# A change to a kernel

A Trainium2 kernel in raw Bass. Each change is traced through the code before it is run; then its result is given, and at the end why.

## The inputs

The reference program's inputs, by name, type and shape:

~~~text
x: float32 [8, 100, 512]
ctx_1024: float32 [8, 722, 512]
L0_xattn_Wq: float32 [512, 512]
L0_xattn_bq: float32 [512]
L0_xattn_Wk: float32 [512, 512]
L0_xattn_bk: float32 [512]
L0_xattn_Wv: float32 [512, 512]
L0_xattn_bv: float32 [512]
L0_xattn_Wo: float32 [512, 512]
L0_xattn_bo: float32 [512]
L0_ffn_theta: float32 [512, 512]
L0_ffn_phi: float32 [512, 512]
L0_ffn_theta_noise: float32 [512, 512]
L0_ffn_phi_noise: float32 [512, 512]
~~~

## The kernel

This version passes the check below.

~~~python
from contextlib import ExitStack
import concourse.bass as bass
from concourse import mybir
F32 = mybir.dt.float32
BF16 = mybir.dt.bfloat16
I32 = mybir.dt.int32
ALU = mybir.AluOpType
ACT = mybir.ActivationFunctionType
AX = mybir.AxisListType.X
P = 128
TWO_PI = 6.283185307179586
TWO_PI_HI = 6.28125
TWO_PI_LO = TWO_PI - TWO_PI_HI
ROUND = 1.5 * 2.0 ** 23
PI_BELOW = 3.1415925
LN_EPS = 1e-5
SUM_TOL = 1e-5
TOP = 40
PIECES = 12
NEWTON_MAX = 28
LOWEST = -3.0e38
class Ring:
    def __init__(self, per_pass):
        self.n, self.per_pass, self.passes = 0, per_pass, 0
    def take(self):
        n = self.n
        self.n += 1
        return n % 2, n, n + self.passes * self.per_pass if self.per_pass else n
def build_kernel(nc, x, ctx_in, Wq, bq, Wk, bk, Wv, bv, Wo, bo, theta, phi, theta_noise, phi_noise, out):
    B, L, D = x.shape
    N = ctx_in.shape[1]
    H = 16
    DH = D // H
    DC = D // P
    G = H // DC
    NC = -(-N // P)
    LAST = N - (NC - 1) * P
    HALF = N // 2
    TH = NC // 2 * L
    SCALE = float(DH) ** -0.5
    NCAND = 8 * PIECES
    cuts = [N * i // PIECES for i in range(PIECES + 1)]
    USES = H + 1 + NC // 2 + 1 + 1 + NC // 2 + 1 + DC
    assert D == DC * P and H == DC * G and N == 2 * HALF and NC % 2 == 0 and USES % 2 == 0
    es = ExitStack()
    with es:
        def sb(name, shape, dt=F32):
            return es.enter_context(nc.sbuf_tensor(name, shape, dt))
        def sem(name):
            return es.enter_context(nc.semaphore(name))
        wq, wk, wv, wo = (sb(n, [P, DC, D]) for n in ("wq", "wk", "wv", "wo"))
        wcos, wsin = sb("wcos", [P, DC, D]), sb("wsin", [P, DC, D])
        ctx_nat = sb("ctx_nat", [P, NC, D])
        ctxT = sb("ctxT", [P, DC, NC * P])
        kT = sb("kT", [P, DC, N])
        v = sb("v", [P, NC, D])
        S = sb("S", [P, H, NC * P])
        pT = sb("pT", [P, G, NC * L])
        qz = sb("qz", [P, DC, G, L])
        q_raw = sb("q_raw", [P, DC, L])
        aT = sb("aT", [P, DC, L])
        xT, x2T = sb("xT", [P, DC, L]), sb("x2T", [P, DC, L])
        ident = sb("ident", [P, P])
        ones = sb("ones", [P, 1])
        bk_c, bq_c, bv_c = sb("bk_c", [P, DC]), sb("bq_c", [P, DC]), sb("bv_c", [P, DC])
        bo_b = sb("bo_b", [L, D])
        xq, xr, xn, x1, x2n, att = (sb(n, [L, D]) for n in ("xq", "xr", "xn", "x1", "x2n", "att"))
        sq = sb("sq", [L, 2, D])
        cand = sb("cand", [L, G, NCAND])
        top = sb("top", [L, G, TOP])
        topz, csum, gk = (sb(n, [L, G, TOP]) for n in ("topz", "csum", "gk"))
        chain0, inv_k = sb("chain0", [L, G, TOP]), sb("inv_k", [L, G, TOP])
        g_max = sb("g_max", [L, G])
        neg_tau = sb("neg_tau", [L, H])
        row_sum = sb("row_sum", [L, H])
        flag = sb("flag", [L, G])
        flag_i = sb("flag_i", [1, G], I32)
        again = sb("again", [P, 32])
        againT = sb("againT", [P, 32])
        again_m = sb("again_m", [P, 1])
        again_i = sb("again_i", [P, 1], I32)
        count, inv_count, total, delta = (sb(n, [L, 1]) for n in ("count", "inv_count", "total", "delta"))
        eps_t = sb("eps_t", [L, 1])
        eps_c = eps_t[:, :]
        scratch = sb("scratch", [L, N], BF16)
        st1, mv1, sd1 = sb("st1", [L, 6]), sb("mv1", [L, 2]), sb("sd1", [L, 2])
        st2, mv2, sd2 = sb("st2", [L, 6]), sb("mv2", [L, 2]), sb("sd2", [L, 2])
        work = es.enter_context(nc.psum_tensor("work", [P, 2, 2, 512], F32))
        tps = es.enter_context(nc.psum_tensor("tps", [P, 2, 512], F32))
        mix_bank = es.enter_context(nc.psum_tensor("mix_bank", [P, 512], F32))
        flag_bank = es.enter_context(nc.psum_tensor("flag_bank", [P, 512], F32))
        mix_ps, flag_ps = mix_bank[:, 0:L], flag_bank[0:1, 0:G]
        in_ctx, in_xq, in_xr = sem("in_ctx"), sem("in_xq"), sem("in_xr")
        in_wk, in_wq, in_wv, in_wo = sem("in_wk"), sem("in_wq"), sem("in_wv"), sem("in_wo")
        in_bias, in_angle = sem("in_bias"), sem("in_angle")
        stored, store_seen = sem("stored"), sem("store_seen")
        pad_zero, ident0, const_ready, bq_scaled = (sem("pad_zero"), sem("ident0"), sem("const_ready"), sem("bq_scaled"))
        dve_const, angle_step = sem("dve_const"), sem("angle_step")
        angle_ready, ffn_w = sem("angle_ready"), sem("ffn_w")
        work_full = sem("work_full")
        xT_ready, q_raw_ready, qz_ready = (sem(n) for n in ("xT_ready", "q_raw_ready", "qz_ready"))
        ctxT_ready, k_ready, v_ready = sem("ctxT_ready"), sem("k_ready"), sem("v_ready")
        s_ready, tau_ready, relu_done = sem("s_ready"), sem("tau_ready"), sem("relu_done")
        flag_ready, flag_sum, verified = sem("flag_ready"), sem("flag_sum"), sem("verified")
        pT_full, pT_ready, mix_full, mix_read = (sem(n) for n in ("pT_full", "pT_ready", "mix_full", "mix_read"))
        att_ready, x1_ready, res_ready = (sem(n) for n in ("att_ready", "x1_ready", "res_ready"))
        find, tau_step, check_step, fix = sem("find"), sem("tau_step"), sem("check_step"), sem("fix")
        scores_seen = sem("scores_seen")
        ln1_stat, ln1_sd, ln1_step, xn_ready = (sem(n) for n in ("ln1_stat", "ln1_sd", "ln1_step", "xn_ready"))
        ln2_stat, ln2_sd, ln2_step, x2n_ready = (sem(n) for n in ("ln2_stat", "ln2_sd", "ln2_step", "x2n_ready"))
        x2T_ready, sq_ready, sqsum_ready, root_ready, y_ready = (
            sem(n) for n in ("x2T_ready", "sq_ready", "sqsum_ready", "root_ready", "y_ready"))
        block = es.enter_context(nc.Block())
        def passes(eng, one_pass, ring=None):
            one_pass(0, True, False)
            if ring:
                ring.passes = 0
                start = ring.n
            with eng.Fori(1, B - 1) as b:
                if ring:
                    ring.passes = b - 1
                one_pass(b, False, False)
            if ring:
                ring.passes = 0
                assert ring.n - start == ring.per_pass
                ring.n = start + (B - 2) * ring.per_pass
            one_pass(B - 1, False, True)
        @block.sync
        def _(sp):
            def load_ctx(b):
                sp.wait_ge(ctxT_ready, NC // 2 * b)
                src = ctx_in[bass.ds(b, 1), :, :]
                sp.dma_start(ctx_nat[:, 0:NC - 1, :],
                             src[:, 0:(NC - 1) * P, :].rearrange("a (c p) d -> p (a c) d", p=P)).then_inc(in_ctx, 16)
                sp.dma_start(ctx_nat[0:LAST, NC - 1, :],
                             src[:, (NC - 1) * P:N, :].rearrange("a p d -> p (a d)")).then_inc(in_ctx, 16)
            def load_x(buf, b, done):
                sp.dma_start(buf[:, :], x[bass.ds(b, 1), :, :].rearrange("a l d -> l (a d)")).then_inc(done, 16)
            def weight(dst, src, done):
                sp.dma_start(dst, src.rearrange("(c p) n -> p c n", p=P)).then_inc(done, 16)
            load_x(xq, 0, in_xq)
            sp.wait_ge(pad_zero, 1)
            load_ctx(0)
            for dst, src in ((bq_c, bq), (bk_c, bk), (bv_c, bv)):
                sp.dma_start(dst[:, :], src.rearrange("(m p) -> p m", p=P),
                             allow_slow_non_contiguous=True).then_inc(in_bias, 16)
            sp.dma_start(bo_b[:, :], bo.rearrange("(a n) -> a n", a=1).broadcast_to([L, D])).then_inc(in_bias, 16)
            weight(wq[:, :, :], Wq, in_wq)
            weight(wk[:, :, :], Wk, in_wk)
            weight(wcos[:, :, :], theta, in_angle)
            weight(v[:, 0:DC, :], theta_noise, in_angle)
            weight(wsin[:, :, :], phi, in_angle)
            weight(wo[:, :, :], Wo, in_wo)
            weight(wv[:, :, :], Wv, in_wv)
            sp.wait_ge(angle_step, 1)
            weight(v[:, 0:DC, :], phi_noise, in_angle)
            def one_pass(b, first, last):
                if not last:
                    sp.wait_ge(xn_ready, b + 1)
                    load_x(xq, b + 1, in_xq)
                if first:
                    load_x(xr, 0, in_xr)
                else:
                    sp.wait_ge(x1_ready, b)
                    load_x(xr, b, in_xr)
                if not last:
                    load_ctx(b + 1)
                if not first:
                    store(b - 1)
                    sp.wait_ge(stored, 16 * b)
                    sp.sem_inc(store_seen, 1)
            def store(b):
                sp.wait_ge(y_ready, b + 1)
                sp.dma_start(out[bass.ds(b, 1), :, :].rearrange("a l d -> l (a d)"), att[:, :]).then_inc(stored, 16)
            passes(sp, one_pass)
            store(B - 1)
            sp.wait_ge(stored, 16 * B)
        @block.gpsimd
        def _(pool):
            pool.memset(ctx_nat[64:P, NC - 1, :], 0.0).then_inc(pad_zero, 1)
            pool.wait_ge(pad_zero, 1)
            pool.memset(S[:, :, N:NC * P], 0.0).then_inc(pad_zero, 1)
            pool.wait_ge(pad_zero, 2)
            pool.memset(ident[:, :], 0.0).then_inc(ident0, 1)
            pool.wait_ge(ident0, 1)
            pool.affine_select(out=ident[:, :], in_=ident[:, :], compare_op=ALU.not_equal, fill=1.0,
                               base=0, pattern=[[-1, P]], channel_multiplier=1).then_inc(const_ready, 1)
            pool.wait_ge(const_ready, 1)
            pool.memset(ones[:, :], 1.0).then_inc(const_ready, 1)
            pool.wait_ge(const_ready, 2)
            pool.memset(qz[:, :, :, :], 0.0).then_inc(const_ready, 1)
            pool.wait_ge(const_ready, 3)
            pool.wait_ge(in_bias, 64)
            pool.tensor_scalar(bq_c[:, :], bq_c[:, :], SCALE, None, ALU.mult).then_inc(bq_scaled, 1)
            pool.wait_ge(bq_scaled, 1)
            def pad_q(b):
                pool.wait_ge(q_raw_ready, b + 1)
                for j in range(G):
                    r = slice(DH * j, DH * (j + 1))
                    pool.tensor_tensor(qz[r, :, j, :], q_raw[r, :, :],
                                       bq_c[r, :].rearrange("p (m a) -> p m a", a=1).broadcast_to([DH, DC, L]),
                                       ALU.add).then_inc(qz_ready, 1)
                    pool.wait_ge(qz_ready, G * b + j + 1)
            def residual(b):
                pool.wait_ge(in_xr, 16 * (b + 1))
                pool.tensor_tensor(xr[:, :], xr[:, :], bo_b[:, :], ALU.add).then_inc(res_ready, 1)
                pool.wait_ge(res_ready, b + 1)
            pad_q(0)
            def one_pass(b, first, last):
                if not first:
                    pass
                if not last:
                    residual(b)
                    pad_q(b + 1)
                else:
                    residual(b)
            passes(pool, one_pass)
        @block.tensor
        def _(pe):
            ring = Ring(USES)
            def take():
                return work[:, ring.take()[0], :, :]
            def transpose_x(src, psum):
                for c in range(DC):
                    last = nc.tensor.transpose(psum[:, c * L:(c + 1) * L], src[:, c * P:(c + 1) * P], ident[0:L, 0:L])
                return last
            def project(psum, lhs, w):
                for c in range(DC):
                    last = nc.tensor.matmul(psum, lhs(c), w(c), start=(c == 0), stop=(c == DC - 1))
                return last
            def q_of(b):
                pe.wait_ge(xT_ready, b + 1)
                pe.wait_ge(v_ready, NC // 2 * b)
                buf = take()
                for m in range(DC):
                    last = project(buf[:, 0, m * L:(m + 1) * L],
                                   lambda c: wq[:, c, m * P:(m + 1) * P], lambda c: xT[:, c, :])
                last.then_inc(work_full, 1)
            def transpose_ctx(b, x2T_before):
                pe.wait_ge(in_ctx, 32 * (b + 1))
                for i in range(NC // 2):
                    if i == 0:
                        pe.wait_ge(x2T_ready, x2T_before)
                    elif i == 1:
                        pe.wait_ge(q_raw_ready, b + 1)
                    else:
                        pe.wait_ge(ctxT_ready, NC // 2 * b + i - 1)
                    buf = take()
                    for j in range(2):
                        for c in range(DC):
                            last = nc.tensor.transpose(buf[:, j, c * P:(c + 1) * P],
                                                       ctx_nat[:, 2 * i + j, c * P:(c + 1) * P], ident[:, :])
                    last.then_inc(work_full, 1)
            def k_of(b, m, squares_before):
                if m == 0:
                    pe.wait_ge(ctxT_ready, NC // 2 * (b + 1))
                elif m == 1:
                    pe.wait_ge(sq_ready, squares_before)
                else:
                    pe.wait_ge(k_ready, DC * b + m - 1)
                buf = take()
                for half in range(2):
                    last = project(buf[:, half, 0:HALF], lambda c: wk[:, c, m * P:(m + 1) * P],
                                   lambda c: ctxT[:, c, half * HALF:(half + 1) * HALF])
                last.then_inc(work_full, 1)
            def v_of(b, i, first, last_pass):
                if i == 0:
                    pe.wait_ge(s_ready, H * (b + 1))
                elif i == 1:
                    if not first:
                        pe.wait_ge(att_ready, b)
                    if not last_pass:
                        pe.wait_ge(xT_ready, b + 2)
                else:
                    pe.wait_ge(v_ready, NC // 2 * b + i - 1)
                buf = take()
                for j in range(2):
                    kc = 2 * i + j
                    last = project(buf[:, j, :], lambda c: ctxT[:, c, kc * P:(kc + 1) * P], lambda c: wv[:, c, :])
                last.then_inc(work_full, 1)
            def scores(b, h):
                if h == 0:
                    pe.wait_ge(k_ready, DC * (b + 1))
                elif h >= 2:
                    pe.wait_ge(s_ready, H * b + h - 1)
                buf = take()
                for half in range(2):
                    last = nc.tensor.matmul(buf[0:L, half, 0:HALF], qz[:, h // G, h % G, :],
                                            kT[:, h // G, half * HALF:(half + 1) * HALF], start=True, stop=True)
                last.then_inc(work_full, 1)
            def transpose_p(b, g):
                pe.wait_ge(verified, DC * b + g + 1)
                for i in range(2 * G):
                    h, half = G * g + i // 2, i % 2
                    if i >= 2:
                        pe.wait_ge(pT_ready, 2 * H * b + 2 * G * g + i - 1)
                    for c in range(NC // 2):
                        kc = half * NC // 2 + c
                        last = nc.tensor.transpose(tps[:, half, c * L:(c + 1) * L],
                                                   S[0:L, h, kc * P:(kc + 1) * P], ident[0:L, 0:L])
                    last.then_inc(pT_full, 1)
            def mix(b, g):
                pe.wait_ge(pT_ready, 2 * (H * b + G * (g + 1)))
                if g == 0:
                    pe.wait_ge(v_ready, NC // 2 * (b + 1))
                else:
                    pe.wait_ge(mix_read, DC * b + g)
                for kc in range(NC):
                    for j in range(G):
                        h = G * g + j
                        last = nc.tensor.matmul(mix_ps[DH * j:DH * (j + 1), :], v[:, kc, DH * h:DH * (h + 1)],
                                                pT[:, j, kc * L:(kc + 1) * L],
                                                start=(kc == 0), stop=(kc == NC - 1))
                last.then_inc(mix_full, 1)
            def sum_flags(b, g):
                pe.wait_ge(flag_ready, DC * b + g + 1)
                nc.tensor.matmul(flag_ps, ones[0:L, :], flag[:, :], start=True, stop=True).then_inc(flag_sum, 1)
            def o_of(b, buf):
                pe.wait_ge(mix_read, DC * (b + 1))
                return project(buf[0:L, 0, :], lambda c: aT[:, c, :], lambda c: wo[:, c, :])
            def xT_of(b, buf):
                pe.wait_ge(xn_ready, b + 1)
                return transpose_x(xn, buf[:, 1, :])
            def x2T_of(b, sem_before, value):
                pe.wait_ge(sem_before, value)
                pe.wait_ge(x2n_ready, b + 1)
                transpose_x(x2n, take()[:, 0, :]).then_inc(work_full, 1)
            def ffn_of(b, sem_before, value):
                pe.wait_ge(sem_before, value)
                pe.wait_ge(x2T_ready, b + 1)
                buf = take()
                project(buf[0:L, 0, :], lambda c: x2T[:, c, :], lambda c: wcos[:, c, :])
                project(buf[0:L, 1, :], lambda c: x2T[:, c, :], lambda c: wsin[:, c, :]).then_inc(work_full, 1)
            pe.wait_ge(const_ready, 3)
            xT_of(0, take()).then_inc(work_full, 1)
            pe.wait_ge(in_wq, 16)
            q_of(0)
            transpose_ctx(0, 0)
            pe.wait_ge(in_wk, 16)
            for m in range(DC):
                k_of(0, m, 0)
            pe.wait_ge(in_wo, 16)
            pe.wait_ge(in_wv, 16)
            def one_pass(b, first, last):
                pe.wait_ge(qz_ready, G * (b + 1))
                for g in range(DC):
                    if not first:
                        transpose_p(b - 1, g)
                        if g == 0:
                            sum_flags(b - 1, DC - 1)
                        mix(b - 1, g)
                    for j in range(G):
                        scores(b, G * g + j)
                pe.wait_ge(s_ready, H * (b + 1) - 1)
                buf = take()
                if not first:
                    end = o_of(b - 1, buf)
                if not last:
                    end = xT_of(b + 1, buf)
                end.then_inc(work_full, 1)
                for i in range(NC // 2):
                    v_of(b, i, first, last)
                sum_flags(b, 0)
                if not first:
                    x2T_of(b - 1, v_ready, NC // 2 * b + 2)
                if not last:
                    q_of(b + 1)
                sum_flags(b, 1)
                if not last:
                    transpose_ctx(b + 1, 0 if first else b)
                if not first:
                    pe.wait_ge(ffn_w, 2)
                    if last:
                        ffn_of(b - 1, v_ready, NC // 2 * (b + 1))
                    else:
                        ffn_of(b - 1, ctxT_ready, NC // 2 * (b + 1) + 2)
                if not last:
                    k_of(b + 1, 0, 0)
                    k_of(b + 1, 1, 0 if first else b)
                sum_flags(b, 2)
                if not last:
                    k_of(b + 1, 2, 0)
                    k_of(b + 1, 3, 0)
            passes(pe, one_pass, ring)
            b = B - 1
            for g in range(DC):
                transpose_p(b, g)
                if g == 0:
                    sum_flags(b, DC - 1)
                mix(b, g)
            pe.wait_ge(x2T_ready, b)
            o_of(b, take()).then_inc(work_full, 1)
            x2T_of(b, sq_ready, b)
            ffn_of(b, att_ready, b + 1)
        @block.scalar
        def _(act):
            ring = Ring(USES)
            def empty():
                slot, n, count_now = ring.take()
                act.wait_ge(work_full, count_now + 1)
                return work[:, slot, :, :]
            def copy(dst, src, **kw):
                return nc.scalar.activation(dst, src, ACT.Copy, **kw)
            def q_of(b):
                copy(q_raw[:, :, :], empty()[:, 0, 0:DC * L].rearrange("p (m l) -> p m l", m=DC),
                     scale=SCALE).then_inc(q_raw_ready, 1)
            def ctxT_of(b, i):
                dst = ctxT[:, :, 2 * i * P:2 * (i + 1) * P].rearrange("p c (j k) -> p j c k", j=2)
                src = empty()
                for j in range(2):
                    last = copy(dst[:, j, :, :], src[:, j, :].rearrange("p (c k) -> p c k", c=DC))
                last.then_inc(ctxT_ready, 1)
            def k_of(b, m):
                nc.scalar.activation(kT[:, m, :].rearrange("p (a n) -> p a n", a=2), empty()[:, :, 0:HALF],
                                     ACT.Identity, bias=bk_c[:, m:m + 1]).then_inc(k_ready, 1)
            def v_of(b, i):
                copy(v[:, 2 * i:2 * i + 2, :], empty()[:, :, :]).then_inc(v_ready, 1)
            def s_of(b, h):
                copy(S[0:L, h, 0:N].rearrange("p (a n) -> p a n", a=2),
                     empty()[0:L, :, 0:HALF]).then_inc(s_ready, 1)
            def relu(b, h):
                if h % G == 0:
                    act.wait_ge(tau_ready, DC * b + h // G + 1)
                nc.scalar.activation(S[0:L, h, 0:N], S[0:L, h, 0:N], ACT.Relu, bias=neg_tau[:, h:h + 1],
                                     accum_out=row_sum[:, h:h + 1]).then_inc(relu_done, 1)
            def pT_of(b, g):
                if g > 0:
                    act.wait_ge(mix_full, DC * b + g)
                for i in range(2 * G):
                    act.wait_ge(pT_full, 2 * H * b + 2 * G * g + i + 1)
                    copy(pT[:, i // 2, i % 2 * TH:(i % 2 + 1) * TH], tps[:, i % 2, 0:TH]).then_inc(pT_ready, 1)
            def mix_of(b, g):
                act.wait_ge(mix_full, DC * b + g + 1)
                nc.scalar.activation(aT[:, g, :], mix_ps, ACT.Identity, bias=bv_c[:, g:g + 1]).then_inc(mix_read, 1)
            def ln_sd(b, mv, sd, stat, done):
                act.wait_ge(stat, b + 1)
                nc.scalar.activation(sd[:, 0:1], mv[:, 1:2], ACT.Sqrt, bias=eps_c).then_inc(done, 1)
            def squares(b):
                nc.scalar.activation(sq[:, :, :], empty()[0:L, :, :], ACT.Square).then_inc(sq_ready, 1)
            def root(b):
                act.wait_ge(sqsum_ready, b + 1)
                nc.scalar.activation(sq[:, 0, :], sq[:, 1, :], ACT.Sqrt).then_inc(root_ready, 1)
            def x2T_of(b):
                copy(x2T[:, :, :], empty()[:, 0, 0:DC * L].rearrange("p (m l) -> p m l", m=DC))\
                    .then_inc(x2T_ready, 1)
            def sines(i, buf):
                act.wait_ge(angle_ready, i + 1)
                nc.scalar.activation(buf[:, :, :], buf[:, :, :], ACT.Sin).then_inc(ffn_w, 1)
            act.wait_ge(dve_const, 3)
            ln_sd(0, mv1, sd1, ln1_stat, ln1_sd)
            copy(xT[:, :, :], empty()[:, 1, 0:DC * L].rearrange("p (m l) -> p m l", m=DC))\
                .then_inc(xT_ready, 1)
            q_of(0)
            for i in range(NC // 2):
                ctxT_of(0, i)
            act.wait_ge(in_bias, 64)
            for m in range(DC):
                k_of(0, m)
            def one_pass(b, first, last):
                for g in range(DC):
                    if not first:
                        pT_of(b - 1, g)
                        mix_of(b - 1, g)
                    for j in range(G):
                        s_of(b, G * g + j)
                        if g == DC - 1:
                            relu(b, j)
                    if g == 1 and not last:
                        ln_sd(b + 1, mv1, sd1, ln1_stat, ln1_sd)
                src = empty()
                if not first:
                    if last:
                        act.wait_ge(stored, 16 * (b - 1))
                    copy(att[:, :], src[0:L, 0, :]).then_inc(att_ready, 1)
                if not last:
                    copy(xT[:, :, :], src[:, 1, 0:DC * L].rearrange("p (m l) -> p m l", m=DC)).then_inc(xT_ready, 1)
                relu(b, G)
                if first:
                    act.wait_ge(angle_step, 9)
                v_of(b, 0)
                relu(b, G + 1)
                v_of(b, 1)
                if first:
                    sines(0, wcos)
                    sines(1, wsin)
                else:
                    ln_sd(b - 1, mv2, sd2, ln2_stat, ln2_sd)
                relu(b, G + 2)
                v_of(b, 2)
                relu(b, G + 3)
                if not first:
                    x2T_of(b - 1)
                relu(b, 2 * G)
                if not last:
                    q_of(b + 1)
                relu(b, 2 * G + 1)
                if not last:
                    ctxT_of(b + 1, 0)
                relu(b, 2 * G + 2)
                if not last:
                    ctxT_of(b + 1, 1)
                relu(b, 2 * G + 3)
                if not last:
                    ctxT_of(b + 1, 2)
                if not first:
                    squares(b - 1)
                for m in range(DC):
                    if not last:
                        k_of(b + 1, m)
                    relu(b, 3 * G + m)
                    if m == 1 and not first:
                        root(b - 1)
            passes(act, one_pass, ring)
            b = B - 1
            for g in range(DC):
                pT_of(b, g)
                mix_of(b, g)
            act.wait_ge(stored, 16 * (B - 1))
            copy(att[:, :], empty()[0:L, 0, :]).then_inc(att_ready, 1)
            ln_sd(b, mv2, sd2, ln2_stat, ln2_sd)
            x2T_of(b)
            squares(b)
            root(b)
        @block.vector
        def _(dve):
            FIND = G + G * (2 * TOP // 8 - 1)
            def layer_norm(b, src, in_wait, stats, mv, sd, dst, stat, sd_done, step, done):
                dve.sem_clear(step)
                in_wait()
                nc.vector.bn_stats(stats[:, :], src[:, :]).then_inc(step, 1)
                dve.wait_ge(step, 1)
                nc.vector.bn_aggr(mv[:, :], stats[:, :]).then_inc(stat, 1)
                dve.wait_ge(sd_done, b + 1)
                nc.vector.reciprocal(sd[:, 1:2], sd[:, 0:1]).then_inc(step, 1)
                dve.wait_ge(step, 2)
                nc.vector.tensor_scalar(dst[:, :], src[:, :], mv[:, 0:1], sd[:, 1:2],
                                        ALU.subtract, ALU.mult).then_inc(done, 1)
            def ln1(b):
                layer_norm(b, xq, lambda: dve.wait_ge(in_xq, 16 * (b + 1)), st1, mv1, sd1, xn,
                           ln1_stat, ln1_sd, ln1_step, xn_ready)
            def thresholds(b, g):
                base = step = 0
                dve.wait_ge(s_ready, H * b + G * (g + 1))
                dve.sem_inc(scores_seen, 1)
                dve.sem_clear(find)
                dve.sem_clear(tau_step)
                for j in range(G):
                    h = G * g + j
                    for i in range(PIECES):
                        last = nc.vector.max(cand[:, j, 8 * i:8 * i + 8], S[0:L, h, cuts[i]:cuts[i + 1]])
                    last.then_inc(find, 1)
                n = G
                for r in range(TOP // 8):
                    for j in range(G):
                        dve.wait_ge(find, base + n - G + j + 1)
                        nc.vector.max(top[:, j, 8 * r:8 * r + 8], cand[:, j, :]).then_inc(find, 1)
                    n += G
                    if r < TOP // 8 - 1:
                        for j in range(G):
                            dve.wait_ge(find, base + n - G + j + 1)
                            nc.vector.match_replace(cand[:, j, :], top[:, j, 8 * r:8 * r + 8], cand[:, j, :],
                                                    LOWEST).then_inc(find, 1)
                        n += G
                assert n == FIND
                dve.wait_ge(find, base + FIND)
                nc.vector.tensor_tensor(topz[:, :, :], top[:, :, :], top[:, :, 0:1].broadcast_to([L, G, TOP]),
                                        ALU.subtract).then_inc(tau_step, 1)
                dve.wait_ge(tau_step, step + 1)
                flat = lambda t: t[:, :, :].rearrange("p g k -> p (g k)")
                nc.vector.tensor_tensor_scan(flat(csum), flat(chain0), flat(topz), 0.0,
                                             ALU.mult, ALU.add).then_inc(tau_step, 1)
                dve.wait_ge(tau_step, step + 2)
                nc.vector.scalar_tensor_tensor(flat(gk), flat(csum), -1.0, flat(inv_k),
                                               ALU.add, ALU.mult).then_inc(tau_step, 1)
                dve.wait_ge(tau_step, step + 3)
                nc.vector.reduce_max(g_max[:, :], gk[:, :, :], AX).then_inc(tau_step, 1)
                dve.wait_ge(tau_step, step + 4)
                nc.vector.scalar_tensor_tensor(neg_tau[:, G * g:G * (g + 1)], g_max[:, :], -1.0, top[:, :, 0],
                                               ALU.mult, ALU.subtract).then_inc(tau_ready, 1)
            def newton(h, n):
                p = S[0:L, h, 0:N]
                nc.vector.tensor_scalar(scratch[:, :], p, 0.0, None, ALU.is_gt, ALU.add,
                                        accum_out=count[:, :]).then_inc(fix, 1)
                dve.wait_ge(fix, n + 1)
                nc.vector.tensor_scalar(scratch[:, :], p, 1.0, None, ALU.mult, ALU.add,
                                        accum_out=total[:, :]).then_inc(fix, 1)
                nc.vector.reciprocal(inv_count[:, :], count[:, :]).then_inc(fix, 1)
                dve.wait_ge(fix, n + 3)
                nc.vector.scalar_tensor_tensor(delta[:, :], total[:, :], -1.0, inv_count[:, :],
                                               ALU.add, ALU.mult).then_inc(fix, 1)
                dve.wait_ge(fix, n + 4)
                nc.vector.tensor_scalar(delta[:, :], delta[:, :], 0.0, None, ALU.max).then_inc(fix, 1)
                dve.wait_ge(fix, n + 5)
                nc.vector.tensor_scalar(p, p, delta[:, :], 0.0, ALU.subtract, ALU.max).then_inc(fix, 1)
                dve.wait_ge(fix, n + 6)
                return n + 6
            def refine(h):
                dve.sem_clear(fix)
                n = newton(h, 0)
                n = newton(h, n)
                nc.vector.tensor_scalar(scratch[:, :], S[0:L, h, 0:N], 1.0, None, ALU.mult, ALU.add,
                                        accum_out=total[:, :]).then_inc(fix, 1)
                dve.wait_ge(fix, n + 1)
                nc.vector.tensor_scalar(again[0:L, 0:1], total[:, :], 1.0 + SUM_TOL, None, ALU.is_gt).then_inc(fix, 1)
                dve.wait_ge(fix, n + 2)
                nc.vector.transpose(againT[:, :], again[:, :]).then_inc(fix, 1)
                dve.wait_ge(fix, n + 3)
                nc.vector.reduce_max(again_m[:, :], againT[:, :], AX).then_inc(fix, 1)
                dve.wait_ge(fix, n + 4)
                nc.vector.tensor_copy(again_i[:, :], again_m[:, :]).then_inc(fix, 1)
                dve.wait_ge(fix, n + 5)
                left = [dve.value_load(again_i[32 * q:32 * q + 1, 0:1], min_val=0, max_val=1) for q in range(P // 32)]
                with dve.If(left[0] + left[1] + left[2] + left[3] > 0):
                    with dve.Fori(0, NEWTON_MAX) as _:
                        dve.sem_clear(fix)
                        newton(h, 0)
            def mark(b, g):
                dve.wait_ge(relu_done, H * b + G * (g + 1))
                nc.vector.tensor_scalar(flag[:, :], row_sum[:, G * g:G * (g + 1)], 1.0 + SUM_TOL, None,
                                        ALU.is_gt).then_inc(flag_ready, 1)
            def settle(b, g):
                dve.sem_clear(check_step)
                dve.wait_ge(flag_sum, DC * b + g + 1)
                nc.vector.tensor_copy(flag_i[:, :], flag_ps).then_inc(check_step, 1)
                dve.wait_ge(check_step, 1)
                for j in range(G):
                    rows_left = dve.value_load(flag_i[0:1, j:j + 1], min_val=0, max_val=L)
                    with dve.If(rows_left > 0):
                        refine(G * g + j)
                dve.sem_inc(verified, 1)
            def check(b, g):
                mark(b, g)
                settle(b, g)
            def tail1(b):
                def x1_of():
                    dve.wait_ge(att_ready, b + 1)
                    dve.wait_ge(res_ready, b + 1)
                    nc.vector.tensor_tensor(x1[:, :], att[:, :], xr[:, :], ALU.add).then_inc(x1_ready, 1)
                    dve.wait_ge(x1_ready, b + 1)
                layer_norm(b, x1, x1_of, st2, mv2, sd2, x2n, ln2_stat, ln2_sd, ln2_step, x2n_ready)
            def tail2(b):
                dve.wait_ge(sq_ready, b + 1)
                nc.vector.tensor_tensor(sq[:, 1, :], sq[:, 0, :], sq[:, 1, :], ALU.add).then_inc(sqsum_ready, 1)
                dve.wait_ge(root_ready, b + 1)
                nc.vector.tensor_tensor(att[:, :], x1[:, :], sq[:, 0, :], ALU.add).then_inc(y_ready, 1)
            def angles(i, w, shift):
                n = [4 * i]
                turns = pT[:, :, :].rearrange("p g n -> p (g n)")[:, 0:DC * D].rearrange("p (c n) -> p c n", c=DC)
                def link(ins):
                    ins.then_inc(angle_step, 1)
                    n[0] += 1
                    dve.wait_ge(angle_step, n[0])
                n[0] = 8 * i
                link(nc.vector.tensor_tensor(w[:, :, :], w[:, :, :], v[:, 0:DC, :], ALU.add))
                link(nc.vector.tensor_scalar(turns, w[:, :, :], shift, 1.0 / TWO_PI, ALU.add, ALU.mult))
                link(nc.vector.tensor_scalar(turns, turns, ROUND, None, ALU.add))
                link(nc.vector.tensor_scalar(turns, turns, ROUND, None, ALU.subtract))
                link(nc.vector.scalar_tensor_tensor(w[:, :, :], turns, -TWO_PI_HI, w[:, :, :], ALU.mult, ALU.add))
                link(nc.vector.scalar_tensor_tensor(w[:, :, :], turns, -TWO_PI_LO, w[:, :, :], ALU.mult, ALU.add))
                link(nc.vector.tensor_scalar(w[:, :, :], w[:, :, :], shift, PI_BELOW, ALU.add, ALU.min))
                link(nc.vector.tensor_scalar(w[:, :, :], w[:, :, :], -PI_BELOW, None, ALU.max))
                dve.sem_inc(angle_ready, 1)
            nc.vector.memset(chain0[:, :, 1:TOP], 1.0)
            nc.vector.memset(chain0[:, :, 0:1], 0.0)
            nc.vector.memset(again[:, :], 0.0)
            for k in range(TOP):
                last = nc.vector.memset(inv_k[:, :, k:k + 1], 1.0 / (k + 1))
            last.then_inc(dve_const, 1)
            nc.vector.memset(eps_c, LN_EPS).then_inc(dve_const, 2)
            dve.wait_ge(dve_const, 3)
            ln1(0)
            dve.wait_ge(in_angle, 48)
            angles(0, wcos, TWO_PI / 4)
            dve.wait_ge(in_angle, 64)
            angles(1, wsin, 0.0)
            def one_pass(b, first, last):
                if not first:
                    check(b - 1, DC - 1)
                thresholds(b, 0)
                if not last:
                    ln1(b + 1)
                thresholds(b, 1)
                check(b, 0)
                thresholds(b, 2)
                if not first:
                    tail1(b - 1)
                check(b, 1)
                thresholds(b, 3)
                check(b, 2)
                if not first:
                    tail2(b - 1)
            passes(dve, one_pass)
            check(B - 1, DC - 1)
            tail1(B - 1)
            tail2(B - 1)
_INS = ["x", "ctx_1024", "L0_xattn_Wq", "L0_xattn_bq", "L0_xattn_Wk", "L0_xattn_bk", "L0_xattn_Wv", "L0_xattn_bv",
        "L0_xattn_Wo", "L0_xattn_bo", "L0_ffn_theta", "L0_ffn_phi", "L0_ffn_theta_noise", "L0_ffn_phi_noise"]
def kernel(**inputs):
    import numpy as np
    import concourse.bacc as bacc
    from concourse.bass_utils import run_bass_kernel_spmd
    nc = bacc.Bacc("TRN2", target_bir_lowering=False, num_devices=1)
    arrays, args = {}, []
    for name in _INS:
        a = np.ascontiguousarray(inputs[name])
        arrays[f"in_{name}"] = a
        args.append(nc.dram_tensor(f"in_{name}", a.shape, mybir.dt.from_np(a.dtype), kind="ExternalInput").ap())
    args.append(nc.dram_tensor("out_y", inputs["x"].shape, F32, kind="ExternalOutput").ap())
    build_kernel(nc, *args)
    r = run_bass_kernel_spmd(nc, [arrays], core_ids=[0])
    return r.results[0]["out_y"]
~~~

## The check

Each version is built for the chip and then run in the instruction-level simulator with its race detector on. The run must end, and the outputs must be finite and agree with the reference within bounds. A version can fail by a data race, a semaphore race, a deadlock, NaN or inf, wrong values, a read of memory that it has not written, or a refusal by the build. The simulator fills memory that was never written with NaN and refuses most reads of bytes that still belong to an earlier tile.

## Change 1, to the kernel above

~~~diff
--- before.py
+++ after.py
@@ -73,8 +73,8 @@
         g_max = sb("g_max", [L, G])
         neg_tau = sb("neg_tau", [L, H])
         row_sum = sb("row_sum", [L, H])
-        flag = sb("flag", [L, G])
-        flag_i = sb("flag_i", [1, G], I32)
+        flag = sb("flag", [L, G + 1])
+        flag_i = sb("flag_i", [1, G + 1], I32)
         again = sb("again", [P, 32])
         againT = sb("againT", [P, 32])
         again_m = sb("again_m", [P, 1])
@@ -89,7 +89,7 @@
         tps = es.enter_context(nc.psum_tensor("tps", [P, 2, 512], F32))
         mix_bank = es.enter_context(nc.psum_tensor("mix_bank", [P, 512], F32))
         flag_bank = es.enter_context(nc.psum_tensor("flag_bank", [P, 512], F32))
-        mix_ps, flag_ps = mix_bank[:, 0:L], flag_bank[0:1, 0:G]
+        mix_ps, flag_ps = mix_bank[:, 0:L], flag_bank[0:1, 0:G + 1]
         in_ctx, in_xq, in_xr = sem("in_ctx"), sem("in_xq"), sem("in_xr")
         in_wk, in_wq, in_wv, in_wo = sem("in_wk"), sem("in_wq"), sem("in_wv"), sem("in_wo")
         in_bias, in_angle = sem("in_bias"), sem("in_angle")
@@ -288,12 +288,13 @@
                     last = nc.tensor.matmul(buf[0:L, half, 0:HALF], qz[:, h // G, h % G, :],
                                             kT[:, h // G, half * HALF:(half + 1) * HALF], start=True, stop=True)
                 last.then_inc(work_full, 1)
-            def transpose_p(b, g):
-                pe.wait_ge(verified, DC * b + g + 1)
-                for i in range(2 * G):
-                    h, half = G * g + i // 2, i % 2
-                    if i >= 2:
-                        pe.wait_ge(pT_ready, 2 * H * b + 2 * G * g + i - 1)
+            def transpose_p(b, g, j):
+                if j == 0:
+                    pe.wait_ge(verified, DC * b + g + 1)
+                h = G * g + j
+                for half in range(2):
+                    if j > 0:
+                        pe.wait_ge(pT_ready, 2 * (H * b + h) + half - 1)
                     for c in range(NC // 2):
                         kc = half * NC // 2 + c
                         last = nc.tensor.transpose(tps[:, half, c * L:(c + 1) * L],
@@ -343,14 +344,18 @@
             pe.wait_ge(in_wv, 16)
             def one_pass(b, first, last):
                 pe.wait_ge(qz_ready, G * (b + 1))
+                if not first:
+                    for j in range(G):
+                        transpose_p(b - 1, 0, j)
                 for g in range(DC):
                     if not first:
-                        transpose_p(b - 1, g)
-                        if g == 0:
-                            sum_flags(b - 1, DC - 1)
                         mix(b - 1, g)
                     for j in range(G):
                         scores(b, G * g + j)
+                        if not first and g < DC - 1:
+                            transpose_p(b - 1, g + 1, j)
+                    if g == 0 and not first:
+                        sum_flags(b - 1, DC - 1)
                 pe.wait_ge(s_ready, H * (b + 1) - 1)
                 buf = take()
                 if not first:
@@ -358,9 +363,10 @@
                 if not last:
                     end = xT_of(b + 1, buf)
                 end.then_inc(work_full, 1)
-                for i in range(NC // 2):
-                    v_of(b, i, first, last)
+                v_of(b, 0, first, last)
                 sum_flags(b, 0)
+                v_of(b, 1, first, last)
+                v_of(b, 2, first, last)
                 if not first:
                     x2T_of(b - 1, v_ready, NC // 2 * b + 2)
                 if not last:
@@ -383,10 +389,10 @@
                     k_of(b + 1, 3, 0)
             passes(pe, one_pass, ring)
             b = B - 1
+            sum_flags(b, DC - 1)
             for g in range(DC):
-                transpose_p(b, g)
-                if g == 0:
-                    sum_flags(b, DC - 1)
+                for j in range(G):
+                    transpose_p(b, g, j)
                 mix(b, g)
             pe.wait_ge(x2T_ready, b)
             o_of(b, take()).then_inc(work_full, 1)
@@ -423,12 +429,12 @@
                     act.wait_ge(tau_ready, DC * b + h // G + 1)
                 nc.scalar.activation(S[0:L, h, 0:N], S[0:L, h, 0:N], ACT.Relu, bias=neg_tau[:, h:h + 1],
                                      accum_out=row_sum[:, h:h + 1]).then_inc(relu_done, 1)
-            def pT_of(b, g):
+            def pT_of(b, g, j):
                 if g > 0:
                     act.wait_ge(mix_full, DC * b + g)
-                for i in range(2 * G):
-                    act.wait_ge(pT_full, 2 * H * b + 2 * G * g + i + 1)
-                    copy(pT[:, i // 2, i % 2 * TH:(i % 2 + 1) * TH], tps[:, i % 2, 0:TH]).then_inc(pT_ready, 1)
+                for half in range(2):
+                    act.wait_ge(pT_full, 2 * (H * b + G * g + j) + half + 1)
+                    copy(pT[:, j, half * TH:(half + 1) * TH], tps[:, half, 0:TH]).then_inc(pT_ready, 1)
             def mix_of(b, g):
                 act.wait_ge(mix_full, DC * b + g + 1)
                 nc.scalar.activation(aT[:, g, :], mix_ps, ACT.Identity, bias=bv_c[:, g:g + 1]).then_inc(mix_read, 1)
@@ -457,12 +463,16 @@
             for m in range(DC):
                 k_of(0, m)
             def one_pass(b, first, last):
+                if not first:
+                    for j in range(G):
+                        pT_of(b - 1, 0, j)
                 for g in range(DC):
                     if not first:
-                        pT_of(b - 1, g)
                         mix_of(b - 1, g)
                     for j in range(G):
                         s_of(b, G * g + j)
+                        if not first and g < DC - 1:
+                            pT_of(b - 1, g + 1, j)
                         if g == DC - 1:
                             relu(b, j)
                     if g == 1 and not last:
@@ -513,7 +523,8 @@
             passes(act, one_pass, ring)
             b = B - 1
             for g in range(DC):
-                pT_of(b, g)
+                for j in range(G):
+                    pT_of(b, g, j)
                 mix_of(b, g)
             act.wait_ge(stored, 16 * (B - 1))
             copy(att[:, :], empty()[0:L, 0, :]).then_inc(att_ready, 1)
@@ -616,21 +627,18 @@
                         newton(h, 0)
             def mark(b, g):
                 dve.wait_ge(relu_done, H * b + G * (g + 1))
-                nc.vector.tensor_scalar(flag[:, :], row_sum[:, G * g:G * (g + 1)], 1.0 + SUM_TOL, None,
-                                        ALU.is_gt).then_inc(flag_ready, 1)
+                nc.vector.tensor_scalar(flag[:, 0:G], row_sum[:, G * g:G * (g + 1)], 1.0 + SUM_TOL, None,
+                                        ALU.is_gt, ALU.add, accum_out=flag[:, G:G + 1]).then_inc(flag_ready, 1)
             def settle(b, g):
                 dve.sem_clear(check_step)
                 dve.wait_ge(flag_sum, DC * b + g + 1)
                 nc.vector.tensor_copy(flag_i[:, :], flag_ps).then_inc(check_step, 1)
                 dve.wait_ge(check_step, 1)
-                for j in range(G):
-                    rows_left = dve.value_load(flag_i[0:1, j:j + 1], min_val=0, max_val=L)
-                    with dve.If(rows_left > 0):
-                        refine(G * g + j)
+                with dve.If(dve.value_load(flag_i[0:1, G:G + 1], min_val=0, max_val=G * L) > 0):
+                    for j in range(G):
+                        with dve.If(dve.value_load(flag_i[0:1, j:j + 1], min_val=0, max_val=L) > 0):
+                            refine(G * g + j)
                 dve.sem_inc(verified, 1)
-            def check(b, g):
-                mark(b, g)
-                settle(b, g)
             def tail1(b):
                 def x1_of():
                     dve.wait_ge(att_ready, b + 1)
@@ -675,22 +683,28 @@
             angles(1, wsin, 0.0)
             def one_pass(b, first, last):
                 if not first:
-                    check(b - 1, DC - 1)
+                    mark(b - 1, 3)
                 thresholds(b, 0)
+                if not first:
+                    settle(b - 1, 3)
                 if not last:
                     ln1(b + 1)
                 thresholds(b, 1)
-                check(b, 0)
+                mark(b, 0)
                 thresholds(b, 2)
+                settle(b, 0)
+                mark(b, 1)
                 if not first:
                     tail1(b - 1)
-                check(b, 1)
                 thresholds(b, 3)
-                check(b, 2)
+                settle(b, 1)
+                mark(b, 2)
                 if not first:
                     tail2(b - 1)
+                settle(b, 2)
             passes(dve, one_pass)
-            check(B - 1, DC - 1)
+            mark(B - 1, 3)
+            settle(B - 1, 3)
             tail1(B - 1)
             tail2(B - 1)
 _INS = ["x", "ctx_1024", "L0_xattn_Wq", "L0_xattn_bq", "L0_xattn_Wk", "L0_xattn_bk", "L0_xattn_Wv", "L0_xattn_bv",
~~~

### Trace

1. The diff in order, without judgement.
- `flag` and `flag_i` widen from G to G + 1 columns, and `flag_ps` becomes `flag_bank[0:1, 0:G + 1]`.
- `transpose_p(b, g, j)` handles one head and writes `tps` halves 0 and 1. It waits on `verified` only at j = 0 and on `pT_ready` at j > 0.
- The PE pass runs group 0 transposes of b - 1 first and interleaves group g + 1 transposes with `scores`. `sum_flags(b - 1, DC - 1)` moves to the end of g = 0.
- `sum_flags(b, 0)` moves between `v_of(b, 0)` and `v_of(b, 1)`.
- The PE epilogue runs `sum_flags(b, DC - 1)` first.
- `pT_of(b, g, j)` and the ACT pass and epilogue get matching per-head loops.
- `mark` gains an `accum_out` column. `settle` nests its four tests under one test of the total. `check` is removed.
- The DVE pass splits each check into `mark` and `settle` at separate places. The epilogue calls both.

2. Widths. The pass asserts H == DC * G with H = 16, and the four-group layout gives DC = 4 and G = 4. `flag` is [L, 5], the matmul output is 5 fp32 columns of one bank, and `flag_i` is [1, 5]. Who writes column 4 before the matmul reads it? `accum_out=flag[:, G:G + 1]` in `mark` does, and `flag_ready` follows on that same instruction. The `ALU.is_gt, ALU.add, accum_out=` form matches the one in `newton`, which sums the comparison results. The VectorE input and both outputs are SBUF fp32. `flag_ps` is copied out by VectorE, which may read PSUM. `max_val=G * L` bounds the sum of four 0/1 columns over L rows. This closes.

3. `tps` reuse. For h = 1, half 0 waits `pT_ready` >= 2*(16b + 1) - 1 = 32b + 1, which is head 0's half 0 copy. Half 1 waits 32b + 2, its half 1 copy. Can j = 0 of group g + 1 overwrite a half still being read? It follows `mix(b - 1, g)`, which waits `pT_ready` >= 2*(16(b - 1) + 4(g + 1)), that is, all eight copies of group g. At group 0 of the next batch, group 3's mix has already waited the same way. This closes.

4. `pT` reuse. `pT_of(b - 1, 1, 0)` waits `mix_full` >= 4(b - 1) + 1, so mix 0 has finished reading `pT`. `mix(b - 1, 1)` then waits for the new copies. `pT_full` for (g, j, half) is 2*(16b + 4g + j) + half + 1, and PE increments it once per half. The counts agree.

5. `S` reuse. `s_of(b, 4)` overwrites S head 4 of b - 1. ACT has by then run `pT_of(b - 1, 1, 0..3)`, each of which waits `pT_full` after the transposes of heads 4 to 7. For heads 12 to 15, PE waits `verified` >= 4b at g = 2, after `settle(b - 1, 3)`. So a refine cannot meet the overwrite.

6. Does that `verified` wait close a cycle? `settle(b - 1, 3)` follows `thresholds(b, 0)`, which needs `s_ready` 16b + 4, and it needs `flag_sum` 4b. PE issues scores 0 to 3 and `sum_flags(b - 1, 3)` within g = 0. `mark(b - 1, 3)` comes before `thresholds(b, 0)` and needs the relus of b - 1, which end ACT's previous pass. No cycle here.

7. Single-buffered `flag`. `mark(b, 1)` overwrites it after `settle(b, 0)` has waited `flag_sum` 4b + 1. `mark(b, 2)` follows `settle(b, 1)`, and `mark(b, 0)` follows `settle(b - 1, 3)`. `flag_ps` is rewritten only after a later `flag_ready`, issued after the copy's `check_step` wait. `check_step` is cleared only after it has been waited to 1. This closes.

8. The DVE waits against ACT's order, first pass b = 0. `mark(0, 0)` needs `relu_done` 4. ACT runs relus 0 to 3 in its g = 3 loop, after `tau_ready` 1, so this is met. `settle(0, 0)` needs PE's `sum_flags(0, 0)`, which comes after `v_of(0, 0)`, whose wait is `s_ready` 16. `mark(0, 1)` needs `relu_done` 8. ACT reaches relu 7 through `sines`, whose `angle_ready` values DVE gave before the pass, and `v_of` 2, whose PE side is free. `tail1` is skipped, so b = 0 goes through this point.

9. Same place at b = 1. DVE now runs `thresholds(b, 2)`, `settle(b, 0)`, `mark(b, 1)`, then `if not first: tail1(b - 1)`. `mark(1, 1)` waits `relu_done, H * b + G * (g + 1)` = 16 + 8 = 24, which is relu(1, 7). What does ACT do before relu(1, 7)? Its unchanged order is `relu(b, G)`, `v_of(b, 0)`, `relu(b, G + 1)`, `v_of(b, 1)`, then for a non-first pass `ln_sd(b - 1, mv2, sd2, ln2_stat, ln2_sd)`, then `relu(b, G + 2)`, `v_of(b, 2)`, `relu(b, G + 3)`.

10. `ln_sd(0, ...)` executes `act.wait_ge(stat, b + 1)`, that is `ln2_stat` >= 1. The only increment of `ln2_stat` is `bn_aggr` in the `layer_norm` called by `tail1`. `tail1(0)` stands after `mark(1, 1)` on DVE. When ACT arrives, relus 0 to 5 of b = 1 are done, so `relu_done` = 16 + 6 = 22. DVE wants 24 while ACT wants `ln2_stat` = 1.

11. Could another instruction break this? `relu_done` is incremented only in `relu`, and all relus are on ACT, behind the waiting `ln_sd`. The Trainium skill says ScalarE's and VectorE's queues are strict FIFO, so neither `relu(b, G + 2)` nor `tail1`'s `bn_aggr` can overtake. In the earlier code `tail1(b - 1)` preceded `check(b, 1)`, so `ln2_stat` came first. That order is lost because the new `mark(b, 1)` sits above `tail1`. PE and the loads supply neither semaphore.

12. Remaining places, briefly. `mark(b, 2)` precedes `tail2(b - 1)`. It needs relu(b, 11), which ACT runs before `squares(b - 1)`, so there is no second cycle: relus 8 to 11 need `tau_ready` 4b + 3, already given, while `q_of` and `ctxT_of` need PE past `sum_flags(b, 1)`, whose flags come from `mark(b, 1)`. `settle(b, 2)` after `tail2` needs PE's `sum_flags(b, 2)`, reached after `k_of` 1, and `root` depends on ACT's m = 1 and on `sqsum_ready` from `tail2`. The epilogue's `sum_flags` follows the `mark` that feeds it.

13. Weighing. The data accesses traced are ordered, and no operand looks illegal. The cycle in steps 9 and 10 is certain on every schedule, since it depends only on program order and semaphore counts. It is met in the first non-first pass, before any output is stored: `store(0)` needs `y_ready` from `tail2(0)`. The forecast is a hang, with VectorE held at `relu_done` 24 and ScalarE at `ln2_stat` 1.

Verdict before the run: it deadlocks (chance of passing: 2 in 100).

### Result

The version deadlocked.

~~~text
DeadlockException: Deadlock detected!
simulate(): machine quiescent with 18 timeline(s) still parked — deadlock:
  Core 0: DVE waits for ACT, ACT waits for DVE.
  The program has branches, so an instruction said to be still to come may never run.
  Core 0: DVE is stuck at I-5813 (TensorScalarPtr, kernel.py:630): relu_done (Sem128) is 22 and must be >= 24. ACT I-2062 (Activation, kernel.py:430) adds 1 on each pass of its loop, and ACT is st
~~~

## Trying a fix

Steps 9 and 10 found this fault. The message shows VectorE stuck on `relu_done` at 22 against 24, the wait of `mark(1, 1)`; its text is cut where ScalarE's wait would stand. The repair must put `tail1(b - 1)`, which supplies `ln2_stat`, before `mark(b, 1)`.

~~~diff
--- before.py
+++ after.py
@@ -694,7 +694,7 @@
                 thresholds(b, 2)
                 settle(b, 0)
+                if not first:
+                    tail1(b - 1)
                 mark(b, 1)
-                if not first:
-                    tail1(b - 1)
                 thresholds(b, 3)
                 settle(b, 1)
~~~

`tail1(b - 1)` now raises `ln2_stat` before VectorE waits for relus 6 and 7. Its own wait on `ln2_sd` needs ScalarE past `v_of(b, 1)`, hence `sum_flags(b, 0)`, whose `mark(b, 0)` is earlier. `x2T_of` precedes `sum_flags(b, 1)` and also gets `x2n_ready` in time. No count or buffer changes. The remaining risk is a race or second cycle hidden by the deadlock; the split checks and interleaved transposes show none. Chance of passing: 88 in 100.

The patched version passed the check.

The pass confirms that the cycle is gone; the patched version was not run on a chip. The patch cures the fault by restoring the order of `tail1(b - 1)` before the wait for group 1's relus. It keeps the split checks and interleaved transposes, and gives up only the issue of `mark(b, 1)` before `tail1(b - 1)`. The "must" above is too strong: by the printed order, moving ScalarE's `ln_sd(b - 1, mv2, sd2, ln2_stat, ln2_sd)` below `relu(b, G + 3)` would also break the cycle; that version was not run.

## Why change 1 failed

A wait placed before the only instruction that lets its producer proceed never ends; this follows from program order and the counts in the code. Before the change, `tail1(b - 1)` stood ahead of `check(b, 1)`, which protected the same relu order on ScalarE. The Trainium skill's PSUM page calls both engine queues strict FIFO, so a chip should hang too (not run).

The trace in hindsight. The forecast was right, and steps 9 and 10 decided it. Step 12 is false in "`q_of` and `ctxT_of` need PE past `sum_flags(b, 1)`": PE issues `q_of(b + 1)` before `sum_flags(b, 1)`, so only `transpose_ctx`, which feeds `ctxT_of`, comes after it. Its finding that `mark(b, 2)` before `tail2(b - 1)` closes no second cycle holds: the patched version keeps that order and ran to the end.

To carry over. When a wait is moved earlier on one engine, list what the producing engine must finish before the awaited count. Confirm that none of it needs a later instruction of the waiting engine, and test the first loop pass in which the conditional work runs.
